# A change to a kernel

A Trainium2 kernel in raw Bass. Each change is traced through the code before it is run; then its result is given, and at the end why.

## The inputs

From the reference program:

~~~python
kernel_name = 'mk_hybrid_d4_jaxref_r8_e2a317'
~~~

The reference program's inputs, by name, type and shape:

~~~text
L0_attn_a_x: float32 [4, 512, 128]
L0_attn_a_rms1_w: float32 [128]
L0_attn_a_rms2_w: float32 [128]
L0_attn_a_in_proj_w: float32 [512, 128]
L0_attn_a_conv_w: float32 [256, 4]
L0_attn_a_conv_b: float32 [256]
L0_attn_a_x_proj_w: float32 [40, 256]
L0_attn_a_dt_proj_w: float32 [256, 8]
L0_attn_a_dt_proj_b: float32 [256]
L0_attn_a_A_log: float32 [256, 16]
L0_attn_a_D_skip: float32 [256]
L0_attn_a_out_proj_w: float32 [128, 256]
L0_attn_a_fc1_w: float32 [256, 128]
L0_attn_a_fc1_b: float32 [256]
L0_attn_a_fc2_w: float32 [256, 256]
L0_attn_a_fc2_b: float32 [256]
L0_attn_a_fc3_w: float32 [128, 256]
L0_attn_a_fc3_b: float32 [128]
L0_attn_b_Wq: float32 [128, 128]
L0_attn_b_bq: float32 [128]
L0_attn_b_Wk: float32 [128, 128]
L0_attn_b_bk: float32 [128]
L0_attn_b_Wv: float32 [128, 128]
L0_attn_b_bv: float32 [128]
L0_attn_b_Wo: float32 [128, 128]
L0_attn_b_bo: float32 [128]
L0_ffn_weight: float32 [128, 128]
L0_ffn_alpha: float32 [1]
L0_ffn_bias: float32 [128]
L1_attn_a_Wq: float32 [128, 128]
L1_attn_a_Wk: float32 [128, 128]
L1_attn_a_Wv: float32 [128, 128]
L1_attn_a_Wo: float32 [128, 128]
L1_attn_a_bo: float32 [128]
L1_attn_b_Wq: float32 [16, 128, 64]
L1_attn_b_Wk: float32 [16, 128, 64]
L1_attn_b_Wv: float32 [16, 128, 64]
L1_attn_b_Wp: float32 [1024, 128]
L1_attn_b_bp: float32 [128]
L1_ffn_k0: bool [256, 512]
L1_ffn_k1: bool [512, 512]
L1_ffn_k2: bool [512, 128]
L1_ffn_s0: float32 []
L1_ffn_s1: float32 []
L1_ffn_s2: float32 []
L2_attn_a_WQ: float32 [128, 128]
L2_attn_a_WK: float32 [128, 128]
L2_attn_a_WV: float32 [128, 128]
L2_attn_b_Wq: float32 [128, 128]
L2_attn_b_bq: float32 [128]
L2_attn_b_Wk: float32 [128, 128]
L2_attn_b_bk: float32 [128]
L2_attn_b_Wv: float32 [128, 128]
L2_attn_b_bv: float32 [128]
L2_attn_b_Wo: float32 [128, 128]
L2_attn_b_bo: float32 [128]
L2_ffn_gate_w: float32 [128, 8]
L2_ffn_gate_b: float32 [8]
L2_ffn_w1: float32 [8, 128, 512]
L2_ffn_b1: float32 [8, 512]
L2_ffn_w2: float32 [8, 512, 128]
L2_ffn_b2: float32 [8, 128]
L3_attn_a_norm_w: float32 [128]
L3_attn_a_norm_b: float32 [128]
L3_attn_a_W_in: float32 [128, 512]
L3_attn_a_conv_w: float32 [256, 4]
L3_attn_a_conv_b: float32 [256]
L3_attn_a_x_proj_w: float32 [256, 33]
L3_attn_a_dt_w: float32 [256]
L3_attn_a_dt_b: float32 [256]
L3_attn_a_A_log: float32 [256, 16]
L3_attn_a_D: float32 [256]
L3_attn_a_W_out: float32 [256, 128]
L3_attn_b_Wq: float32 [128, 128]
L3_attn_b_bq: float32 [128]
L3_attn_b_Wk: float32 [128, 128]
L3_attn_b_bk: float32 [128]
L3_attn_b_Wv: float32 [128, 128]
L3_attn_b_bv: float32 [128]
L3_attn_b_W1: float32 [128, 128]
L3_attn_b_b1: float32 [128]
L3_attn_b_W2: float32 [128, 16]
L3_attn_b_b2: float32 [16]
L3_ffn_w_gate: int32 [384, 128]
L3_ffn_w_up: int32 [384, 128]
L3_ffn_w_down: int32 [128, 384]
~~~

## The kernel

This version passes the check below. Parts that the changes do not touch are left out, as marked.

~~~python
from contextlib import ExitStack
import concourse.bass as bass
from concourse import mybir
P = 128
BATCH = 4
T = 512
NB = 2
H = 16
DH = P // H
KT = T // P
DI = 2 * P
NS = 16
E = 8
# ... lines 14 to 19 left out
SLOTS = (2 * NB * T + E * (P - 1)) // P
WIDE = 144
# ... lines 22 to 51 left out
    def sem(self, name):
        s = self.sem_ctx.enter_context(self.nc.semaphore(f"{self.name}_{name}"))
        self.sems.append(s)
        return s
# ... lines 56 to 72 left out
    def __init__(self, st, mean_bank, var_bank, out=None):
# ... lines 74 to 106 left out
def prepare(g, x_dram, wd, cut):
    nc = g.nc
    with Stage(g, "prep") as st:
# ... lines 110 to 116 left out
        with nc.Block() as block:
            @block.sync
            def _(sp):
# ... lines 120 to 125 left out
                part = SLOTS * WIDE
# ... lines 127 to 162 left out
def ternary_ffn(g, name):
    with Stage(g, name) as st:
        ln = Norm(st, (0, 1), (2, 3))
        out_ready, added = st.sem("out_ready"), st.sem("added")
        with g.nc.Block() as block:
# ... lines 168 to 172 left out
            def _(pe):
                ln.tensor(pe)
                for b in range(NB):
                    pe.wait_ge(ln.done, b + 1)
                    pe.matmul(g.ps[:, 4 + b, :], g.tern[:, :], g.xn[:, b, :], start=True, stop=True).then_inc(out_ready, 1)
# ... lines 178 to 181 left out
            def _(dve):
                ln.vector(dve)
                for b in range(NB):
                    dve.wait_ge(out_ready, b + 1)
                    dve.scalar_tensor_tensor(out=g.xs[:, b, :], in0=g.ps[:, 4 + b, :], scalar=g.w("f0_b"), in1=g.xs[:, b, :],
                                             op0=ALU.add, op1=ALU.add).then_inc(added, 1)
def connection_ffn(g, name):
# ... lines 189 to 192 left out
    with Stage(g, name) as st:
# ... lines 194 to 198 left out
        x_part, x_rest, y_part, y_rest, hidden, whole_in, hi, rest_in, mid, lo, out_ready, added = (
            st.sem(n) for n in ("x_part", "x_rest", "y_part", "y_rest", "hidden", "whole_in", "hi", "rest_in", "mid", "lo", "out_ready", "added"))
# ... lines 201 to 209 left out
        with g.nc.Block() as block:
# ... lines 211 to 214 left out
            def _(pe):
                ln.tensor(pe)
                for b in range(NB):
                    for p in range(PARTS):
                        pe.wait_ge((x_part, y_part)[b], p + 1)
                        for f in range(FT):
                            mm = pe.matmul(g.ps[:, 4 * b + f, :], w0[:, f * P:(f + 1) * P], xc[:, b, p, :], start=(p == 0), stop=(p == PARTS - 1))
                            if p == PARTS - 1:
                                mm.then_inc(hidden, 1)
# ... lines 224 to 227 left out
                for k in range(FT):
                    for p in range(PARTS):
                        wait_part(k, p)
                        for f in range(FT):
                            mm = pe.matmul(g.ps[:, f, :], w1[:, k * FF + f * P:k * FF + (f + 1) * P], h[:, 0, 0, k, p, :],
                                           start=(k == 0 and p == 0), stop=(k == FT - 1 and p == PARTS - 1))
                            if k == FT - 1 and p == PARTS - 1:
                                mm.then_inc(hidden, 1)
# ... lines 236 to 238 left out
                for f in range(FT):
# ... lines 240 to 243 left out
                    mm.then_inc(hidden, 1)
                for b in range(NB):
# ... lines 246 to 251 left out
                    mm.then_inc(out_ready, 1)
            @block.scalar
            def _(act):
                ln.scalar(act)
                for n in range(2 * TILES):
                    layer, b, f = tile(n)
                    act.wait_ge(hidden, n + 1)
# ... lines 259 to 271 left out
            def _(dve):
                ln.vector(dve)
                dve.wait_ge(ln.done, 1)
                split_x(dve, 0, x_part, x_rest)
                def leave(n):
                    layer, b, f = tile(n)
                    dve.wait_ge(whole_in, n + 1)
                    if n >= DEEP:
                        dve.wait_ge(lo, n - DEEP + 1)
                    dve.tensor_tensor(rest[:, n % DEEP, :], whole[:, n % DEEP, :], h[:, layer, b, f, 0, :], ALU.subtract).then_inc(rest_in, 1)
                leave(0)
                for n in range(2 * TILES):
                    layer, b, f = tile(n)
                    if n + 1 < 2 * TILES and (n + 1) % FT:
                        leave(n + 1)
                    dve.wait_ge(mid, n + 1)
                    dve.tensor_tensor(h[:, layer, b, f, 2, :], rest[:, n % DEEP, :], h[:, layer, b, f, 1, :], ALU.subtract).then_inc(lo, 1)
                    if n + 1 < 2 * TILES and (n + 1) % FT == 0:
                        leave(n + 1)
                for b in range(NB):
                    dve.wait_ge(out_ready, b + 1)
                    dve.scalar_tensor_tensor(out=g.xs[:, b, :], in0=g.ps[:, 4 * b, :], scalar=g.w("f1_s", 2, 1), in1=g.xs[:, b, :],
                                             op0=ALU.mult, op1=ALU.add).then_inc(added, 1)
def gated_ffn(g, name, x_dram=None, out_dram=None, i=None):
    NH = HID // P
    wg, wu, wd = g.gated[:, 0:HID], g.gated[:, HID:2 * HID], g.gated[:, 2 * HID:]
    with Stage(g, name) as st:
        ln = Norm(st, (0, 4), (1, 5))
        th = st.sb("th", [P, NB, NH, T])
        gate_ready, tanh_ready, half, up_ready = st.sem("gate_ready"), st.sem("tanh_ready"), st.sem("half"), st.sem("up_ready")
        act_ready, out_ready, added = st.sem("act_ready"), st.sem("out_ready"), st.sem("added")
        stored, x_loaded = st.sem("stored"), st.sem("x_loaded")
        last = out_dram is not None
        result = g.xn if last else g.xs
        with g.nc.Block() as block:
            @block.sync
            def _(sp):
                st.clear_spent(sp)
                if last:
                    for b in range(NB):
                        sp.wait_ge(added, b + 1)
                        sp.dma_start(out_dram[bass.ds(i * NB + b, 1), :, :].rearrange("b p t -> (b p) t"), g.xn[:, b, :]).then_inc(stored, 16)
                        sp.dma_start(g.xs[:, b, :], x_dram[bass.ds(NB + b - i * NB, 1), :, :].rearrange("b p t -> (b p) t")).then_inc(x_loaded, 16)
                    sp.wait_ge(stored, 16 * NB)
                    sp.wait_ge(x_loaded, 16 * NB)
            @block.tensor
            def _(pe):
                ln.tensor(pe)
                for b in range(NB):
                    pe.wait_ge(ln.done, b + 1)
                    for f in range(NH):
                        mm = pe.matmul(g.ps[:, 4 * b + f, :], wg[:, f * P:(f + 1) * P], g.xn[:, b, :], start=True, stop=True)
                    mm.then_inc(gate_ready, 1)
                for b in range(NB):
                    pe.wait_ge(half, b + 1)
                    for f in range(NH):
                        mm = pe.matmul(g.ps[:, 4 * b + f, :], wu[:, f * P:(f + 1) * P], g.xn[:, b, :], start=True, stop=True)
                    mm.then_inc(up_ready, 1)
                for b in range(NB):
                    pe.wait_ge(act_ready, b + 1)
                    for f in range(NH):
                        mm = pe.matmul(g.ps[:, 4 * b + 3, :], wd[:, f * P:(f + 1) * P], th[:, b, f, :], start=(f == 0), stop=(f == NH - 1))
                    mm.then_inc(out_ready, 1)
            @block.scalar
            def _(act):
                ln.scalar(act)
                for b in range(NB):
                    act.wait_ge(gate_ready, b + 1)
                    act.activation(th[:, b, :, :], g.ps[:, 4 * b:4 * b + NH, :], ACT.Tanh, scale=0.5).then_inc(tanh_ready, 1)
            @block.vector
            def _(dve):
                ln.vector(dve)
                for b in range(NB):
                    dve.wait_ge(tanh_ready, b + 1)
                    dve.scalar_tensor_tensor(out=th[:, b, :, :], in0=th[:, b, :, :], scalar=1.0, in1=g.ps[:, 4 * b:4 * b + NH, :],
                                             op0=ALU.add, op1=ALU.mult).then_inc(half, 1)
                for b in range(NB):
                    dve.wait_ge(up_ready, b + 1)
                    dve.wait_ge(half, b + 1)
                    dve.scalar_tensor_tensor(out=th[:, b, :, :], in0=th[:, b, :, :], scalar=0.5, in1=g.ps[:, 4 * b:4 * b + NH, :],
                                             op0=ALU.mult, op1=ALU.mult).then_inc(act_ready, 1)
                for b in range(NB):
                    dve.wait_ge(out_ready, b + 1)
# ... lines 355 to 362 stand in the diff
        ln = Norm(st, (4, 5), (6, 7))
        lg = st.sb("lg", [P, NT, E])
        hit = st.sb("hit", [P, NT, E])
        picks_of = st.sb("picks_of", [P, 2, NT, E])
        top = st.sb("top", [P, NT, 1])
        mask = st.sb("mask", [P, NT, E], BF16)
        below = st.sb("below", [P, P], BF16)
        ones = st.sb("ones", [P, E])
        count = st.sb("count", [P, E])
        over = st.sb("over", [P, E, E])
        tiles_of = st.sb("tiles_of", [P, E])
        end = st.sb("end", [P, E])
        base = st.sb("base", [P, E])
        limit = st.sb("limit", [P, E])
        place = st.sb("place", [P, NT, E])
        taken = st.sb("taken", [P, 2, NT, E])
        slot_f = st.sb("slot_f", [P, 2 * NT])
        slot = st.sb("slot", [P, 2 * NT], U32)
        past = st.sb("past", [P, SLOTS, E])
        start = st.sb("start", [P, SLOTS, E])
        expert_f = st.sb("expert_f", [P, SLOTS])
        expert_of = st.sb("expert_of", [P, SLOTS], I32)
        last = st.sb("last", [P, SLOTS])
        valid = st.sb("valid", [P, SLOTS])
        spare = st.sb("spare", [P, SLOTS])
        row_f = st.sb("row_f", [P, SLOTS])
        row = st.sb("row", [P, SLOTS], U32)
        tok = st.sb("tok", [P, 2, NT, WIDE])
        xg = st.sb("xg", [P, SLOTS, WIDE])
        away = st.sb("away", [P, AHEAD, 2 * NT])
        lane = st.sb("lane", [P, AHEAD, NT])
        where = st.sb("where", [P, 2, NT, P])
        xt = st.sb("xt", [P, 2, max(GROUPS), P])
        wall = st.sb("wall", [P, E, SET])
        wsel = st.sb("wsel", [P, 3, SET])
        h = st.sb("h", [P, 2, FT, P])
        y = st.sb("y", [P, SLOTS, P])
        back = st.sb("back", [P, NT, 2, P])
        both = st.sb("both", [P, NT, P])
        mask_t = st.sb("mask_t", [E, NT, P])
        b2_t = st.sb("b2_t", [E, P])
        gate_ready, picks, mask_ready = st.sem("gate_ready"), st.sem("picks"), st.sem("mask_ready")
        cleared, tri_ready, ones_ready, ids = (st.sem(n) for n in ("cleared", "tri_ready", "ones_ready", "ids"))
        counted, ranked, layout, slots_ready, plan = (st.sem(n) for n in ("counted", "ranked", "layout", "slots_ready", "plan"))
# ... lines 407 to 419 stand in the diff
        counts = g.ps[:, 2, 0:NT * E].rearrange("p (t e) -> p t e", e=E)
        ranks = g.ps[:, 1, 0:NT * E].rearrange("p (t e) -> p t e", e=E)
        with g.nc.Block() as block:
            @block.sync
            def _(sp):
                st.clear_spent(sp)
# ... lines 426 to 438 stand in the diff
            @block.tensor
            def _(pe):
                ln.tensor(pe)
                for b in range(NB):
                    pe.wait_ge(ln.done, b + 1)
                    for t in range(KT):
                        mm = pe.matmul(gate[:, b * KT + t, :], g.xn[:, b, t * P:(t + 1) * P], g.w("e2_gw"), start=True, stop=True)
                mm.then_inc(gate_ready, 1)
                for b in range(NB):
                    for t in range(KT):
                        mm = pe.transpose(g.ps[:, 6 + b, t * P:(t + 1) * P], g.xn[:, b, t * P:(t + 1) * P], g.w("ident"))
                    mm.then_inc(tok_turned, 1)
                pe.transpose(g.ps[0:E, 3, 0:P], g.w("e2_b2"), g.w("ident")).then_inc(b2_turned, 1)
                pe.wait_ge(mask_ready, 1)
                flat = mask.rearrange("p t e -> p (t e)")
                pe.matmul(g.ps[:, 2, 0:NT * E], g.cb[:, ONES:ONES + P], flat, start=True, stop=True).then_inc(counted, 1)
                pe.wait_ge(tri_ready, 1)
                pe.matmul(g.ps[:, 1, 0:NT * E], below[:, :], flat, start=True, stop=False)
                for j in range(1, NT):
                    mm = pe.matmul(g.ps[:, 1, j * E:NT * E], g.cb[:, ONES:ONES + P], flat[:, 0:(NT - j) * E], start=False, stop=(j == NT - 1))
                mm.then_inc(ranked, 1)
                pe.wait_ge(tok_in, 2 * NB)
                for b in range(NB):
                    for t in range(b * KT, (b + 1) * KT):
                        at = (t - b * KT) * P
                        pe.matmul(g.ps[0:E, 6 + b, at:at + P], picks_of[:, 0, t, :], g.w("ident"), start=True, stop=False)
                        mm = pe.matmul(g.ps[0:E, 6 + b, at:at + P], picks_of[:, 1, t, :], g.w("ident"), start=False, stop=True)
                    mm.then_inc(mask_turned, 1)
                def gather(k):
                    pe.wait_ge(where_ready, k + 1)
                    if k >= 2:
                        pe.wait_ge(x_in, k - 1)
                    for t in range(NT):
                        mm = pe.matmul(g.ps[:, 4 + k % 2, 0:P], tok[:, 0, t, 0:P], where[:, k % 2, t, :], start=(t == 0), stop=(t == NT - 1))
                    mm.then_inc(x_turned, 1)
                def turn(k):
                    pe.wait_ge(group_in[k], 16)
                    pe.wait_ge(x_in, k - 1)
                    for j in range(GROUPS[k]):
                        mm = pe.transpose(g.ps[:, 4 + k % 2, j * P:(j + 1) * P], xg[:, first_of[k] + j, 0:P], g.w("ident"))
                    mm.then_inc(x_turned, 1)
                def hidden_products(n):
                    pe.wait_ge(chosen, n + 1)
                    k = group_of[n]
                    if n == first_of[k]:
                        pe.wait_ge(x_in, k + 1)
                    if n >= 2:
                        pe.wait_ge(relu, n - 1)
                    for f in range(FT):
                        mm = pe.matmul(g.ps[:, n % 2, f * P:(f + 1) * P], wsel[:, n % 3, f * P:(f + 1) * P],
                                       xt[:, k % 2, n - first_of[k], :], start=True, stop=True)
                    mm.then_inc(hidden, 1)
                def results(n):
                    pe.wait_ge(relu, n + 1)
                    if n >= 2:
                        pe.wait_ge(y_in, n - 1)
                    for f in range(FT):
                        mm = pe.matmul(g.ps[:, 2 + n % 2, 0:P], h[:, n % 2, f, :], wsel[:, n % 3, FF + f * P:FF + (f + 1) * P],
                                       start=(f == 0), stop=(f == FT - 1))
                    mm.then_inc(out_ready, 1)
                gather(0)
                gather(1)
                hidden_products(0)
                for n in range(AHEAD - 1):
                    if n + 2 < AHEAD:
                        gather(n + 2)
                    hidden_products(n + 1)
                    results(n)
                results(AHEAD - 1)
                turn(AHEAD)
                hidden_products(AHEAD)
                for n in range(AHEAD, SLOTS):
                    if n == first_of[group_of[n]] and group_of[n] + 1 < groups:
                        turn(group_of[n] + 1)
                    if n + 1 < SLOTS:
                        hidden_products(n + 1)
                    results(n)
                pe.wait_ge(b2_in, 1)
                pe.wait_ge(mask_in, NB)
                for c in range(NT // 2):
# ... lines 519 to 527 left out
            def _(act):
                ln.scalar(act)
                for b in range(NB):
                    act.wait_ge(tok_turned, b + 1)
                    act.wait_ge(cleared, 1)
                    for k in range(2):
                        act.activation(tok[:, k, b * KT:(b + 1) * KT, 0:P], g.ps[:, 6 + b, :].rearrange("p (t c) -> p t c", c=P), ACT.Copy).then_inc(tok_in, 1)
# ... lines 535 to 539 left out
                def x_copy(k):
                    act.wait_ge(x_turned, k + 1)
                    if k >= 2:
                        act.wait_ge(hidden, first_of[k - 1])
                    act.activation(xt[:, k % 2, 0:GROUPS[k], :], g.ps[:, 4 + k % 2, 0:GROUPS[k] * P].rearrange("p (t c) -> p t c", c=P), ACT.Copy).then_inc(x_in, 1)
                def choose(n):
                    if n >= 3:
                        act.wait_ge(out_ready, n - 2)
                    e = act.value_load(expert_of[0:1, n:n + 1], min_val=0, max_val=E - 1)
                    act.activation(wsel[:, n % 3, :], wall.rearrange("p e c -> p (e c)")[:, bass.ds(e * SET, SET)], ACT.Copy).then_inc(chosen, 1)
                act.wait_ge(experts_ready, 1)
                act.wait_ge(expert_in, 16 * 2 * E)
# ... lines 552 to 556 left out
                for n in range(AHEAD):
                    if n + 2 < AHEAD:
# ... lines 559 to 562 left out
                x_copy(AHEAD)
                for n in range(AHEAD, SLOTS):
                    if n == first_of[group_of[n]] and group_of[n] + 1 < groups:
                        x_copy(group_of[n] + 1)
                    if n + 2 < SLOTS:
                        choose(n + 2)
            @block.vector
            def _(dve):
# ... lines 571 to 614 left out
                dve.tensor_tensor(away[:, :, :], bcast(slot_f[:, :], 1, AHEAD), bcast(g.w("e2_step", 0, AHEAD), 2, 2 * NT), ALU.subtract).then_inc(lane_step, 1)
# ... lines 616 to 620 left out
                dve.tensor_tensor(past[:, :, :], tile_no, bcast(end[:, :], 1, SLOTS), ALU.is_ge).then_inc(plan, 1)
# ... lines 622 to 627 left out
                def place_tokens(k):
                    if k == 0:
                        dve.wait_ge(lanes_ready, 1)
                    if k >= 2:
                        dve.wait_ge(x_turned, k - 1)
                    dve.tensor_tensor(where[:, k % 2, :, :], bcast(lane[:, k, :], 2, P), bcast(g.w("e2_lane"), 1, NT), ALU.is_equal).then_inc(where_ready, 1)
                place_tokens(0)
                place_tokens(1)
                dve.tensor_tensor(start[:, :, :], tile_no, bcast(base[:, :], 1, SLOTS), ALU.is_ge).then_inc(plan, 1)
                dve.scalar_tensor_tensor(out=limit[:, :], in0=base[:, :], scalar=float(P), in1=count[:, :], op0=ALU.mult, op1=ALU.add).then_inc(plan, 1)
                dve.wait_ge(plan, 4)
                dve.tensor_tensor(start[:, :, :], start[:, :, :], past[:, :, :], ALU.subtract).then_inc(plan, 1)
                dve.wait_ge(plan, 5)
                dve.tensor_tensor(start[:, :, :], start[:, :, :], bcast(limit[:, :], 1, SLOTS), ALU.mult).then_inc(plan, 1)
                dve.wait_ge(plan, 6)
                dve.tensor_reduce(last[:, :], start[:, :, :], AX.X, ALU.add).then_inc(plan, 1)
                dve.wait_ge(plan, 7)
                dve.tensor_tensor(valid[:, :], g.w("e2_slot"), last[:, :], ALU.is_lt).then_inc(plan, 1)
                dve.tensor_scalar(spare[:, :], g.w("e2_slot"), float(2 * NB * T), None, ALU.add).then_inc(plan, 1)
                dve.wait_ge(plan, 9)
                dve.tensor_tensor(row_f[:, :], spare[:, :], valid[:, :], ALU.mult).then_inc(plan, 1)
                dve.wait_ge(plan, 10)
                dve.tensor_tensor(spare[:, :], spare[:, :], row_f[:, :], ALU.subtract).then_inc(rows_plan, 1)
                def rows_of(k):
                    if k < AHEAD:
                        a, z = 0, AHEAD
                        dve.wait_ge(ids_in, 16)
                        dve.wait_ge(rows_plan, 1)
                    else:
                        a, z = first_of[k], first_of[k + 1]
                        dve.wait_ge(group_in[k], 16)
                    dve.tensor_tensor(row_f[:, a:z], xg[:, a:z, P], valid[:, a:z], ALU.mult).then_inc(rows_step, 1)
                    dve.wait_ge(rows_step, max(k - AHEAD + 1, 0) + 1)
                    dve.tensor_tensor(row[:, a:z], row_f[:, a:z], spare[:, a:z], ALU.add).then_inc(rows_ready, 1)
                def relus(n):
                    dve.wait_ge(hidden, n + 1)
                    if n >= 2:
                        dve.wait_ge(out_ready, n - 1)
                    for f in range(FT):
                        ins = dve.tensor_scalar(h[:, n % 2, f, :], g.ps[:, n % 2, f * P:(f + 1) * P], wsel[:, n % 3, 2 * FF + f:2 * FF + f + 1], 0.0,
                                                ALU.add, ALU.max)
                    ins.then_inc(relu, 1)
                def take_result(n):
                    dve.wait_ge(out_ready, n + 1)
                    dve.tensor_copy(y[:, n, :], g.ps[:, 2 + n % 2, 0:P]).then_inc(y_in, 1)
                place_tokens(2)
                relus(0)
                for n in range(AHEAD - 1):
                    if n + 3 < AHEAD:
                        place_tokens(n + 3)
                    relus(n + 1)
                    take_result(n)
                take_result(AHEAD - 1)
                rows_of(0)
                rows_of(AHEAD)
                relus(AHEAD)
                for n in range(AHEAD, SLOTS):
                    if n + 1 == first_of[group_of[n] + 1] and group_of[n] + 1 < groups:
                        rows_of(group_of[n] + 1)
                    if n + 1 < SLOTS:
                        relus(n + 1)
                    take_result(n)
                for c in range(NT // 2 + 2):
                    if c < NT // 2:
                        dve.wait_ge(back_in[c], 16)
                        dve.tensor_tensor(both[:, 2 * c:2 * c + 2, :], back[:, 2 * c:2 * c + 2, 0, :], back[:, 2 * c:2 * c + 2, 1, :], ALU.add).then_inc(summed, 1)
                    if c >= 2:
                        dve.wait_ge(total, c - 1)
                        b, at = (c - 2) // 2, (c - 2) % 2 * 2 * P
                        dve.tensor_tensor(g.xs[:, b, at:at + 2 * P], g.xs[:, b, at:at + 2 * P], g.ps[:, 4 + c - 2, 0:2 * P], ALU.add).then_inc(added, 1)
            @block.gpsimd
            def _(pool):
                pool.memset(tok.rearrange("p k t w -> p (k t) w")[:, :, P:WIDE], 0.0).then_inc(cleared, 1)
                pool.memset(ones[:, :], 1.0).then_inc(ones_ready, 1)
                pool.tensor_copy(below[:, :], g.w("tri_t")).then_inc(tri_ready, 1)
                pool.wait_ge(cleared, 1)
                pool.tensor_copy(tok.rearrange("p k t w -> p (k t) w")[:, :, P], g.w("e2_id")).then_inc(ids, 1)
                pool.tensor_copy(wall[:, :, 2 * FF:SET], g.w("e2_b1").rearrange("p (e f) -> p e f", f=FT)).then_inc(ids, 1)
                pool.wait_ge(ids, 2)
                pool.wait_ge(slots_ready, 1)
                for b in range(NB):
# ... lines 709 to 723 stand in the diff
    N = NB * KT
    blocks = [(0, t) for t in range(KT)] + [(1, t) for t in reversed(range(KT))]
    width = lambda n: (blocks[n][1] + 1) * P
    with Stage(g, name) as st:
        ln = Norm(st, (0, 1), (2, 3))
        q = st.sb("q", [P, NB, T])
        k = st.sb("k", [P, NB, T])
        v = st.sb("v", [P, NB, KT, P])
        later = st.sb("later", [P, T])
        none = st.sb("none", [P, 2, T])
        s = st.sb("s", [P, 3, T])
        pr = st.sb("pr", [P, 3, T])
        prt = st.sb("prt", [P, 2, KT, P])
        m = st.sb("m", [P, N])
        neg = st.sb("neg", [P, N])
        total = st.sb("total", [P, N])
        inv = st.sb("inv", [P, N])
        proj, q_in, k_in, v_in, later_in = (st.sem(n) for n in ("proj", "q_in", "k_in", "v_in", "later_in"))
        score, found, masked, max_ready, neg_ready, prob, inverse, norm = (
            st.sem(n) for n in ("score", "found", "masked", "max_ready", "neg_ready", "prob", "inverse", "norm"))
        turned, turned_in, out_ready, added = (st.sem(n) for n in ("turned", "turned_in", "out_ready", "added"))
        q_bank, k_bank, v_bank, score_bank = (4, 2), (5, 3), (6, 7), (0, 1, 4)
        def out(n):
            b, t = blocks[n]
            return g.ps[:, 7 if n == N - 1 else 5 + b, t * P:(t + 1) * P]
        with g.nc.Block() as block:
            @block.sync
            def _(sp):
                st.clear_spent(sp)
            @block.tensor
            def _(pe):
                ln.tensor(pe)
                for b in range(NB):
                    pe.wait_ge(ln.done, b + 1)
                    pe.matmul(g.ps[:, q_bank[b], :], g.w("s2_wq"), g.xn[:, b, :], start=True, stop=True).then_inc(proj, 1)
                    pe.matmul(g.ps[:, k_bank[b], :], g.w("s2_wk"), g.xn[:, b, :], start=True, stop=True).then_inc(proj, 1)
                    for t in range(KT):
                        mm = pe.matmul(g.ps[:, v_bank[b], t * P:(t + 1) * P], g.xn[:, b, t * P:(t + 1) * P], g.w("s2_wv"), start=True, stop=True)
                    mm.then_inc(proj, 1)
                def scores(n):
                    b, t = blocks[n]
                    pe.wait_ge(q_in, b + 1)
                    pe.wait_ge(k_in, b + 1)
                    if n >= 3:
                        pe.wait_ge(masked, n - 2)
                    pe.matmul(g.ps[:, score_bank[n % 3], 0:width(n)], q[:, b, t * P:(t + 1) * P], k[:, b, 0:width(n)],
                              start=True, stop=True).then_inc(score, 1)
                def turns(n):
                    pe.wait_ge(norm, n + 1)
                    if n >= 2:
                        pe.wait_ge(turned_in, n - 1)
                    else:
                        pe.wait_ge(q_in if n == 0 else k_in, 2)
                    for j in range(blocks[n][1] + 1):
                        mm = pe.transpose(g.ps[:, 2 + n % 2, j * P:(j + 1) * P], pr[:, n % 3, j * P:(j + 1) * P], g.w("ident"))
                    mm.then_inc(turned, 1)
                def values(n):
                    b, t = blocks[n]
                    pe.wait_ge(v_in, b + 1)
                    pe.wait_ge(turned_in, n + 1)
                    for j in range(t + 1):
                        mm = pe.matmul(out(n), v[:, b, j, :], prt[:, n % 2, j, :], start=(j == 0), stop=(j == t))
                    mm.then_inc(out_ready, 1)
                for n in range(3):
                    scores(n)
                for n in range(N):
                    turns(n)
                    if n + 3 < N:
                        scores(n + 3)
                    if n >= 1:
                        values(n - 1)
                values(N - 1)
            @block.scalar
            def _(act):
                ln.scalar(act)
                for b in range(NB):
                    act.wait_ge(proj, 3 * b + 1)
                    act.activation(q[:, b, :], g.ps[:, q_bank[b], :], ACT.Copy, scale=scale).then_inc(q_in, 1)
                    act.wait_ge(proj, 3 * b + 3)
                    act.activation(v[:, b, :, :], g.ps[:, v_bank[b], :].rearrange("p (t c) -> p t c", c=P), ACT.Copy).then_inc(v_in, 1)
# ... lines 804 to 809 left out
                def take_turned(n):
                    act.wait_ge(turned, n + 1)
                    if n >= 2:
                        act.wait_ge(out_ready, n - 1)
# ... lines 814 to 821 left out
            def _(dve):
# ... lines 823 to 850 left out
                for n in range(N):
# ... lines 852 to 854 left out
                    if n == KT + 1:
                        dve.wait_ge(out_ready, KT)
                        dve.tensor_tensor(g.xs[:, 0, :], g.xs[:, 0, :], g.ps[:, 5, :], ALU.add).then_inc(added, 1)
                dve.wait_ge(out_ready, N - 1)
                dve.tensor_tensor(g.xs[:, 1, P:T], g.xs[:, 1, P:T], g.ps[:, 6, P:T], ALU.add).then_inc(added, 1)
                dve.wait_ge(out_ready, N)
# ... lines 861 to 864 left out
def linear_attention(g, name):
    NT = NB * KT
    BY_DVE = 4
    with Stage(g, name) as st:
# ... lines 869 to 883 left out
        kv, kv_in, att, att_in, att_copy, att_cut, num, out_in, out_ready, added = (
            st.sem(n) for n in ("kv", "kv_in", "att", "att_in", "att_copy", "att_cut", "num", "out_in", "out_ready", "added"))
# ... lines 886 to 888 left out
        with g.nc.Block() as block:
# ... lines 890 to 894 left out
            def _(pe):
# ... lines 896 to 936 left out
                for i in range(NT):
# ... lines 938 to 975 left out
                    if i == 5:
                        pe.wait_ge(out_in, KT)
                        pe.wait_ge(z_in, 2)
                        pe.matmul(g.ps[:, 0, :], g.w("l1_wo"), o[:, 0, :], start=True, stop=True).then_inc(out_ready, 1)
# ... lines 980 to 982 left out
                pe.matmul(g.ps[:, 1, :], g.w("l1_wo"), o[:, 1, :], start=True, stop=True).then_inc(out_ready, 1)
# ... lines 984 to 1058 left out
            def _(dve):
# ... lines 1060 to 1088 left out
                for i in range(NT):
# ... lines 1090 to 1109 left out
                    if i == 6:
                        dve.wait_ge(out_ready, 1)
# ... lines 1112 to 1114 left out
                dve.wait_ge(out_ready, 2)
                dve.scalar_tensor_tensor(out=g.xs[:, 1, :], in0=g.ps[:, 1, :], scalar=g.w("l1_bo"), in1=g.xs[:, 1, :],
                                         op0=ALU.add, op1=ALU.add).then_inc(added, 1)
def mamba(g, name, w, variant):
# ... lines 1119 to 1130 left out
    st = Stage(g, name)
    with st:
# ... lines 1133 to 1151 left out
        inv_var, again, again_log, again_r, x_mid, x_in, pads = (
            st.sem(n) for n in ("inv_var", "again", "again_log", "again_r", "x_mid", "x_in", "pads"))
# ... lines 1154 to 1159 left out
        y_steps, y_ready, y_first, out_ready, added, resid = (st.sem(n) for n in ("y_steps", "y_ready", "y_first", "out_ready", "added", "resid"))
# ... lines 1161 to 1170 left out
        with g.nc.Block() as block:
# ... lines 1172 to 1175 left out
            def _(pe):
                ln.tensor(pe)
                def convolve(b, f):
                    pe.wait_ge(x_in, b + 1)
# ... lines 1180 to 1260 left out
                for b in range(NB):
# ... lines 1262 to 1268 left out
                    mm.then_inc(out_ready, 1)
# ... lines 1270 to 1454 left out
            def _(dve):
# ... lines 1456 to 1460 left out
                for b in range(NB):
# ... lines 1462 to 1465 left out
                    if variant == 0:
                        ins.then_inc(x_in, 1)
                    else:
                        ins.then_inc(x_mid, 1)
                        dve.wait_ge(x_mid, b + 1)
                        dve.tensor_scalar(dst, dst, g.w("m3_nb"), None, ALU.add).then_inc(x_in, 1)
# ... lines 1472 to 1552 left out
                if variant == 0:
                    for b in range(NB):
                        dve.wait_ge(out_ready, b + 1)
# ... lines 1556 to 1567 left out
                else:
                    for b in range(NB):
                        dve.wait_ge(out_ready, b + 1)
# ... lines 1571 to 1578 left out
def narrow_attention(g, name, w, causal, scale):
    LEAD = 33 if causal else 28
    LAG = 4 if causal else 3
    UN = NB * 4
    SLOTS = 8 * UN
# ... lines 1584 to 1587 left out
    AHEAD = 2
    HALF = P // 2
    ONES_PAIR = 1.0 + 0x3F80 / 2.0 ** 23
    with Stage(g, name) as st:
# ... lines 1592 to 1611 left out
        filled, first_q, first_k, more_q, more_k, sent, stacked, first_k_in = (
            st.sem(n) for n in ("filled", "first_q", "first_k", "more_q", "more_k", "sent", "stacked", "first_k_in"))
# ... lines 1614 to 1633 left out
        with g.nc.Block() as block:
            @block.sync
            def _(sp):
# ... lines 1637 to 1659 left out
                for u in range(UN):
                    send_max(u)
                    if u + AHEAD < UN:
                        if u + AHEAD == 4:
                            sp.wait_ge(sent, 2 * SENDS)
                        for x in range(2):
                            load(sp, u + AHEAD, x, stacked)
                        sp.wait_ge(stacked, (u + AHEAD) * LOADS + LOADS // 2)
                    if u < 2:
                        sp.wait_ge(cut_pool, PARTS)
                        for j in range(len(Q_PART)):
                            send(sp, 1, u, j, 0, 4, sent)
                    sp.wait_ge(m_rows, 64 * (u + 1))
            @block.tensor
            def _(pe):
# ... lines 1675 to 1749 left out
                for s in range(SLOTS):
# ... lines 1751 to 1766 left out
                for n in range((SLOTS - 1 - LAG) // 2 + 1, 4 * UN):
# ... lines 1768 to 1776 left out
            def _(act):
# ... lines 1778 to 1795 left out
                for s in range(SLOTS):
# ... lines 1797 to 1805 left out
            def _(pool):
# ... lines 1807 to 1844 left out
                if causal:
                    zero_fill = pool.to_reg(0.0)
                    cut_max(1)
                    for s in range(SLOTS):
# ... lines 1849 to 1855 left out
            def _(dve):
# ... lines 1857 to 1911 left out
                for s in range(SLOTS):
# ... lines 1913 to 1929 left out
def wide_attention(g, name):
    PAIRS = H // 2
    UN = NB * PAIRS
    STEPS = UN * KT
    scale = HE ** -0.5
    with Stage(g, name) as st:
# ... lines 1936 to 1949 left out
        inverse, spread, spread_in, pv, at_ready, out_ready, added = (
            st.sem(n) for n in ("inverse", "spread", "spread_in", "pv", "at_ready", "out_ready", "added"))
# ... lines 1952 to 1957 left out
        with g.nc.Block() as block:
# ... lines 1959 to 1969 left out
            def _(pe):
# ... lines 1971 to 2026 left out
                def output(b):
# ... lines 2028 to 2039 left out
                    mm.then_inc(out_ready, 1)
# ... lines 2041 to 2116 left out
            def _(dve):
# ... lines 2118 to 2129 left out
                def output(b):
                    dve.wait_ge(out_ready, b + 1)
# ... lines 2132 to 2153 left out
def relu_attention(g, name):
    UN = NB * 4
    XS = 2 * NB
    AFTER = 5
    with Stage(g, name) as st:
# ... lines 2159 to 2180 left out
        turned, turned_in, hidden, hid_in, zraw, z_in, z_mean, z_c, z_sq, z_var, z_log, z_std, k_ready, q_ready, q_sq = (
            st.sem(n) for n in ("turned", "turned_in", "hidden", "hid_in", "zraw", "z_in", "z_mean", "z_c", "z_sq", "z_var", "z_log", "z_std", "k_ready", "q_ready", "q_sq"))
# ... lines 2183 to 2201 left out
        with g.nc.Block() as block:
# ... lines 2203 to 2206 left out
            def _(pe):
# ... lines 2208 to 2228 left out
                def hide(x):
# ... lines 2230 to 2232 left out
                    pe.matmul(g.ps[:, HIDDEN[x], :], g.w("r3_w1"), rt[:, x % 2, :], start=True, stop=True).then_inc(hidden, 1)
# ... lines 2234 to 2321 left out
            def _(act):
# ... lines 2323 to 2329 left out
                def take_turned(x):
                    act.wait_ge(turned, x + 1)
                    if x >= 2:
                        act.wait_ge(hidden, x - 1)
                    act.activation(rt[:, x % 2, :], g.ps[:, TURNED[x], :], ACT.Copy).then_inc(turned_in, 1)
                def gelu(x):
                    act.wait_ge(hidden, x + 1)
# ... lines 2337 to 2525 left out
def network(nc, x_dram, wd, experts, boold, intd, out_dram, cols, cut):
    ctx = ExitStack()
    with ctx:
# ... lines 2529 to 2542 left out
        g.slots = nc.dram_tensor("slots", [SLOTS * P, WIDE], F32, kind="Internal").ap()
        g.rows = nc.dram_tensor("rows", [2 * NB * T + SLOTS * P, P], F32, kind="Internal").ap()
# ... lines 2545 to 2572 left out
def _pack(inp):
# ... lines 2574 to 2674 left out
    put("e2_tile", over(np.arange(SLOTS, dtype=f)))
    put("e2_slot", (r[:, None] + 128 * np.arange(SLOTS)[None, :]).astype(f))
# ... lines 2677 to 2726 left out
~~~

## The check

Each version is built for the chip and then run in the instruction-level simulator with its race detector on. The run must end, and the outputs must be finite and agree with the reference within bounds. A version can fail by a data race, a semaphore race, a deadlock, NaN or inf, wrong values, a read of memory that it has not written, or a refusal by the build. The simulator fills memory that was never written with NaN and refuses most reads of bytes that still belong to an earlier tile.

## Change 1, to the kernel above

~~~diff
--- before.py
+++ after.py
@@ -355,8 +355,8 @@
                     dve.tensor_tensor(result[:, b, :], g.xs[:, b, :], g.ps[:, 4 * b + 3, :], ALU.add).then_inc(added, 1)
 def expert_ffn(g, name):
     NT = NB * KT
-    AHEAD = 5
-    GROUPS = (1,) * AHEAD + (1, 2, 4, 4, 4, 3)
+    AHEAD = 6
+    GROUPS = (1,) * AHEAD + (1, 2, 4, 4, 4, 2)
     first_of = [sum(GROUPS[:k]) for k in range(len(GROUPS) + 1)]
     group_of = [k for k in range(len(GROUPS)) for _ in range(GROUPS[k])]
     with Stage(g, name) as st:
@@ -407,13 +407,14 @@
         experts_ready, rows_plan, rows_step = st.sem("experts_ready"), st.sem("rows_plan"), st.sem("rows_step")
         tok_turned, tok_in, mask_turned, mask_in, b2_turned, b2_in = (
             st.sem(n) for n in ("tok_turned", "tok_in", "mask_turned", "mask_in", "b2_turned", "b2_in"))
-        expert_in, sent, x_turned, x_in = (st.sem(n) for n in ("expert_in", "sent", "x_turned", "x_in"))
+        sent, returned = [st.sem(f"sent{k}") for k in range(2)], [st.sem(f"returned{k}") for k in range(2)]
+        expert_in, x_turned, x_in = (st.sem(n) for n in ("expert_in", "x_turned", "x_in"))
         lane_step, lanes_ready, where_ready = st.sem("lane_step"), st.sem("lanes_ready"), st.sem("where_ready")
         ids_in = st.sem("ids_in")
         groups = len(GROUPS)
         group_in = [st.sem(f"group_in{k}") for k in range(groups)]
-        chosen, hidden, relu, out_ready, y_in, rows_ready, returned = (
-            st.sem(n) for n in ("chosen", "hidden", "relu", "out_ready", "y_in", "rows_ready", "returned"))
+        chosen, hidden, relu, out_ready, y_in, rows_ready = (
+            st.sem(n) for n in ("chosen", "hidden", "relu", "out_ready", "y_in", "rows_ready"))
         back_in = [st.sem(f"back_in{c}") for c in range(NT // 2)]
         summed, total, added = st.sem("summed"), st.sem("total"), st.sem("added")
         gate = g.ps[:, 0, 0:NT * E].rearrange("p (t e) -> p t e", e=E)
@@ -426,13 +427,15 @@
                 for e in range(E):
                     sp.dma_start(wall[:, e, 0:FF], g.experts[0, :, e * FF:(e + 1) * FF]).then_inc(expert_in, 16)
                     sp.dma_start(wall[:, e, FF:2 * FF], g.experts[1, :, e * FF:(e + 1) * FF]).then_inc(expert_in, 16)
-                sp.wait_ge(sent, 16 * 2 * NT)
+                for k in range(2):
+                    sp.wait_ge(sent[k], 16 * NT)
                 for k in range(AHEAD, groups):
                     a, z = first_of[k] * P, first_of[k + 1] * P
                     sp.dma_start(xg[:, first_of[k]:first_of[k + 1], :], g.slots[a:z, :].rearrange("(t p) w -> p t w", p=P)).then_inc(group_in[k], 16)
                     if k == AHEAD:
                         sp.dma_start(xg[:, 0:AHEAD, P:WIDE], g.slots[0:AHEAD * P, P:WIDE].rearrange("(t p) w -> p t w", p=P)).then_inc(ids_in, 16)
-                sp.wait_ge(returned, 16 * SLOTS)
+                for k in range(2):
+                    sp.wait_ge(returned[k], 16 * ((SLOTS + 1 - k) // 2))
                 for c in range(NT // 2):
                     rows = g.rows[4 * c * P:4 * (c + 1) * P, :].rearrange("(t p k) c -> p t k c", p=P, k=2)
                     sp.dma_start(back[:, 2 * c:2 * c + 2, :, :], rows).then_inc(back_in[c], 16)
@@ -709,15 +712,20 @@
                     pool.wait_ge(tok_in, 2 * b + 2)
                     for t in range(b * KT, (b + 1) * KT):
                         for k in range(2):
+                            if t >= 1:
+                                pool.wait_ge(sent[k], 16 * t)
                             pool.indirect_dma_start(g.slots[:, :], bass.IndirectOffsetOnAxis(ap=slot[:, k * NT + t:k * NT + t + 1], axis=0),
-                                                    tok[:, k, t, :], None).then_inc(sent, 16)
+                                                    tok[:, k, t, :], None).then_inc(sent[k], 16)
                 for n in range(SLOTS):
                     pool.wait_ge(rows_ready, 1 if n < AHEAD else group_of[n] - AHEAD + 2)
                     pool.wait_ge(y_in, n + 1)
+                    if n >= 2:
+                        pool.wait_ge(returned[n % 2], 16 * (n // 2))
                     pool.indirect_dma_start(g.rows[:, :], bass.IndirectOffsetOnAxis(ap=row[:, n:n + 1], axis=0),
-                                            y[:, n, :], None).then_inc(returned, 16)
-                pool.wait_ge(sent, 16 * 2 * NT)
-                pool.wait_ge(returned, 16 * SLOTS)
+                                            y[:, n, :], None).then_inc(returned[n % 2], 16)
+                for k in range(2):
+                    pool.wait_ge(sent[k], 16 * NT)
+                    pool.wait_ge(returned[k], 16 * ((SLOTS + 1 - k) // 2))
                 pool.dma_reset()
 def single_head_attention(g, name):
     scale = P ** -0.5
~~~

### Trace

1. Hunks in order.
- Constants: `AHEAD` 5 to 6, last entry of `GROUPS` 3 to 2. Touches `away`, `lane`, `first_of`, `group_of`, `group_in`, `xg` ranges, `xt` halves and banks 4/5.
- Semaphores: `sent` and `returned` become lists of two; the other names keep their creation.
- Sync block: waits on `sent[k]` for `16 * NT`, and on `returned[k]` for `16 * ((SLOTS + 1 - k) // 2)`.
- Pool block: a wait before each scatter from `tok` to `g.slots` from t = 1, a wait before each scatter from `y` to `g.rows` from n = 2, and split final waits before `dma_reset`.

2. Group sizes. `SLOTS` = (2·2·512 + 8·127) // 128 = 3064 // 128 = 23. The new sum is 6 + 1 + 2 + 4 + 4 + 4 + 2 = 23. `first_of` = 0,1,2,3,4,5,6,7,9,13,17,21,23; `groups` = 12; `group_in` gets 12 semaphores. `max(GROUPS)` stays 4, so `xt` keeps its shape and a group fills at most 4·128 = 512 fp32, one bank.

3. Space. `away` grows by 16·4 = 64 bytes and `lane` by 8·4 = 32 bytes per partition. Growth is small. Semaphores grow by three; the printed list of this stage gives 57 besides those of `Norm`. The Trainium skill's overview gives 256 per core; the allocation of neighbouring stages is left out, but 57 plus a norm's worth is far below it.

4. Constants for the sixth tile. `away` subtracts `bcast(g.w("e2_step", 0, AHEAD), 2, 2 * NT)`, now six columns. Does `e2_step` hold six? The `put` for it is left out. The call names a start and a count, whereas `g.w("e2_lane")` and `g.w("e2_slot")` name none, so a slice of a longer constant is suggested, not proved. This stays open. The lines turning `away` into `lane` are also left out; the printed shapes follow `AHEAD`.

5. Scatters of tokens. For t = 0 neither k waits. At t = 1, k = 0 the wait is `sent[0]` >= 16; exactly one DMA (t = 0) has incremented `sent[0]`. At t = 4 the wait is 64 with four earlier DMAs; at t = 7 it is 112 with seven. The final value is 8·16 = 128 = `16 * NT`. Could a later DMA help meet an earlier wait? The next DMA on `sent[k]` is issued only after the wait for the previous one, so at most one is in flight per semaphore. That meets the DMA page's warning in the Trainium skill on two in-flight DMAs sharing a semaphore.

6. Does a pool wait block its own source? The wait for t needs only DMA t−1, already issued, and a DMA waits on nothing after issue. At the b boundary, `pool.wait_ge(tok_in, 2 * b + 2)` depends on ScalarE copies that wait for `tok_turned` and `cleared`, neither behind a scatter. No cycle.

7. Sync reads of `g.slots`. It waits `sent[0]` >= 128 and `sent[1]` >= 128, all sixteen scatters. Then k = 6 loads `xg[:, 6:7, :]`, followed by `xg[:, 0:6, P:WIDE]` with `ids_in`; k = 7 loads 7:9; k = 11 loads 21:23. These ranges are disjoint, and each has its own semaphore. Padding rows of `g.slots` rest on the fill in `prepare`, sized by `part = SLOTS * WIDE`; its lines are left out, but `SLOTS` has not changed. The newly read piece, ids of tile 5, was inside the range read before as group 5.

8. Scatters of results. n = 2 waits `returned[0]` >= 16 after n = 0; n = 3 waits `returned[1]` >= 16 after n = 1; n = 11 waits `returned[1]` >= 80 after 1,3,5,7,9; n = 22 waits `returned[0]` >= 176 after the eleven evens 0..20. Totals: evens 12, formula (24 // 2) = 12; odds 11, formula (23 // 2) = 11. Sync and Pool final waits therefore match 192 and 176, and the `back` loads start with every row landed.

9. `row` readiness. `rows_of(0)` covers 0:6 after `ids_in`, rows_step target max(−5, 0) + 1 = 1. `rows_of(6)` covers 6:7, target 2. In the loop, n = 6 calls `rows_of(7)`, n = 8 calls 8, 12 calls 9, 16 calls 10, 20 calls 11 (target 7); n = 22 makes none. Pool waits 1 for n < 6, 2 for n = 6, 3 for n = 7 and 8, and 7 for n = 21 and 22. Seven calls give seven increments. Exact.

10. Early tiles on TensorE. gather 0, gather 1, hidden 0; then trips n = 0..3 issue gathers 2..5, trip 4 issues none, and hidden 1..5 with results 0..4 follow. `gather(5)` waits `where_ready` 6 and `x_in` 4, so `x_copy(3)` has emptied bank 5. VectorE calls `place_tokens` 0, 1, 2, then 3, 4, 5 in trips 0..2. `place_tokens(5)` waits `x_turned` 4, so `gather(3)` has read `where[:, 1]`. It sits before `relus(3)`, while TensorE issues `gather(3)` in trip 1 before `hidden_products(2)`. No loop of waits.

11. Parity at the switch. `turn(6)` uses bank 4 and waits `x_in` 5, so `x_copy(4)` has emptied it; `gather(5)` used bank 5. `x_copy(6)` writes `xt[:, 0]`, last used by tile 4, and waits `hidden` >= `first_of[5]` = 5, exactly tile 4's product. `turn(7)` uses bank 5 and waits `x_in` 6. `x_copy(8)` waits `hidden` >= 7, freeing group 6's half. `turn(11)` is issued at n = 17, bank 5, waiting `x_in` 10; `x_copy(11)` waits `hidden` >= `first_of[10]` = 17, the end of group 9. Both `turn(11)` and `x_copy(11)` handle two tiles, matching 21 and 22.

12. Deadlock at the switch? VectorE reaches `rows_of(0)` after `take_result(5)`; that needs `results(5)`, which needs `relus(5)`, issued in trip 4. `rows_of(0)` needs `ids_in`, which needs only the scatters of step 5. `turn(6)` needs `group_in[6]`, from the same source. `rows_of(6)` precedes `relus(6)`, and `turn(6)` and `hidden_products(6)` do not depend on `relus(6)`. The ScalarE trips 0..5 are partly left out; the printed guard `if n + 2 < AHEAD` has the same form as the other engines. `choose(7)` needs `out_ready` 5, given by `results(4)` before `turn(6)`. No cycle in the printed lines.

13. Result buffers. `hidden_products(n)` on bank n%2 waits `relu` n−1, `results(n)` on bank 2 + n%2 waits `y_in` n−1; neither depends on `AHEAD`. At the tail, banks 4 and 5 are reused for the sums after `hidden_products(21)` has waited `x_in` 12, the last copy. `pool.dma_reset()` comes after both pairs of full counts, so no scatter is in flight then.

14. Weighing. Every count of the split semaphores is exact and has one in-flight DMA per semaphore; all group indices close at 23. The riskiest new access is the sixth column of `e2_step`, whose packing is left out; if it were short, wrong values would follow. The riskiest printed access is the read of `g.rows` into `back`, closed by `sp.wait_ge(returned[k], 16 * ((SLOTS + 1 - k) // 2))`. The forecast is a pass.

Verdict before the run: it passes the check (chance of passing: 87 in 100).

### Result

The version passed the check.

## Why change 1 passed

A near version failed with a semaphore race:

~~~text
SemaphoreRace: Pool (I-9067) waits for semaphore $179 L2f_sent >= 16, which can be met by Pool (I-9061) (incremented it to 16) and also by Pool (I-9064) (incremented it to 32): on hardware the wait may pass after either.
~~~

From that version to this one:

~~~diff
--- before.py
+++ after.py
@@ -408,11 +408,12 @@
         tok_turned, tok_in, mask_turned, mask_in, b2_turned, b2_in = (
             st.sem(n) for n in ("tok_turned", "tok_in", "mask_turned", "mask_in", "b2_turned", "b2_in"))
-        expert_in, sent, x_turned, x_in = (st.sem(n) for n in ("expert_in", "sent", "x_turned", "x_in"))
+        sent, returned = [st.sem(f"sent{k}") for k in range(2)], [st.sem(f"returned{k}") for k in range(2)]
+        expert_in, x_turned, x_in = (st.sem(n) for n in ("expert_in", "x_turned", "x_in"))
         lane_step, lanes_ready, where_ready = st.sem("lane_step"), st.sem("lanes_ready"), st.sem("where_ready")
         ids_in = st.sem("ids_in")
         groups = len(GROUPS)
         group_in = [st.sem(f"group_in{k}") for k in range(groups)]
-        chosen, hidden, relu, out_ready, y_in, rows_ready, returned = (
-            st.sem(n) for n in ("chosen", "hidden", "relu", "out_ready", "y_in", "rows_ready", "returned"))
+        chosen, hidden, relu, out_ready, y_in, rows_ready = (
+            st.sem(n) for n in ("chosen", "hidden", "relu", "out_ready", "y_in", "rows_ready"))
         back_in = [st.sem(f"back_in{c}") for c in range(NT // 2)]
         summed, total, added = st.sem("summed"), st.sem("total"), st.sem("added")
@@ -427,5 +428,6 @@
                     sp.dma_start(wall[:, e, 0:FF], g.experts[0, :, e * FF:(e + 1) * FF]).then_inc(expert_in, 16)
                     sp.dma_start(wall[:, e, FF:2 * FF], g.experts[1, :, e * FF:(e + 1) * FF]).then_inc(expert_in, 16)
-                sp.wait_ge(sent, 16 * 2 * NT)
+                for k in range(2):
+                    sp.wait_ge(sent[k], 16 * NT)
                 for k in range(AHEAD, groups):
                     a, z = first_of[k] * P, first_of[k + 1] * P
@@ -433,5 +435,6 @@
                     if k == AHEAD:
                         sp.dma_start(xg[:, 0:AHEAD, P:WIDE], g.slots[0:AHEAD * P, P:WIDE].rearrange("(t p) w -> p t w", p=P)).then_inc(ids_in, 16)
-                sp.wait_ge(returned, 16 * SLOTS)
+                for k in range(2):
+                    sp.wait_ge(returned[k], 16 * ((SLOTS + 1 - k) // 2))
                 for c in range(NT // 2):
                     rows = g.rows[4 * c * P:4 * (c + 1) * P, :].rearrange("(t p k) c -> p t k c", p=P, k=2)
@@ -710,15 +713,18 @@
                     for t in range(b * KT, (b + 1) * KT):
                         for k in range(2):
-                            if 2 * t + k >= 2:
-                                pool.wait_ge(sent, 16 * (2 * t + k - 1))
+                            if t >= 1:
+                                pool.wait_ge(sent[k], 16 * t)
                             pool.indirect_dma_start(g.slots[:, :], bass.IndirectOffsetOnAxis(ap=slot[:, k * NT + t:k * NT + t + 1], axis=0),
-                                                    tok[:, k, t, :], None).then_inc(sent, 16)
+                                                    tok[:, k, t, :], None).then_inc(sent[k], 16)
                 for n in range(SLOTS):
                     pool.wait_ge(rows_ready, 1 if n < AHEAD else group_of[n] - AHEAD + 2)
                     pool.wait_ge(y_in, n + 1)
+                    if n >= 2:
+                        pool.wait_ge(returned[n % 2], 16 * (n // 2))
                     pool.indirect_dma_start(g.rows[:, :], bass.IndirectOffsetOnAxis(ap=row[:, n:n + 1], axis=0),
-                                            y[:, n, :], None).then_inc(returned, 16)
-                pool.wait_ge(sent, 16 * 2 * NT)
-                pool.wait_ge(returned, 16 * SLOTS)
+                                            y[:, n, :], None).then_inc(returned[n % 2], 16)
+                for k in range(2):
+                    pool.wait_ge(sent[k], 16 * NT)
+                    pool.wait_ge(returned[k], 16 * ((SLOTS + 1 - k) // 2))
                 pool.dma_reset()
 def single_head_attention(g, name):
~~~

The riskiest place is the new throttle before each Pool scatter. The near version kept one `sent` and waited `pool.wait_ge(sent, 16 * (2 * t + k - 1))`. At t = 1, k = 0 that is `sent >= 16` with two scatters already issued. The message names that wait (I-9067) and two increments that can meet it, I-9061 to 16 and I-9064 to 32.

The rule comes from the message: a wait must not be satisfiable by an increment that it does not count and that is ordered neither after the wait nor after the increments it counts. The Trainium skill's DMA page gives the hardware reason: each of the 16 engines posts its own +1, so two DMAs in flight on one semaphore can fill a count between them.

The passing version uses `sent[k]` with `pool.wait_ge(sent[k], 16 * t)`. Before scatter t on that semaphore exactly t scatters have been issued, so the wait needs all of them, and one at most is in flight. `returned[n % 2]` with `16 * (n // 2)` does the same: at n = 22 it waits for 176 after eleven even scatters.

The kernel before the change shared `sent` too, but waited only for the full `16 * 2 * NT`, which no subset can reach. In the near version an early pass would only loosen the throttle, since its full waits before the readers stayed; any effect on a chip is not run.

The trace in hindsight. The forecast was right. Step 5 decided it: one DMA at most in flight per semaphore, tied to the skill's warning; step 8 did the same for `returned`, with totals of 192 and 176. Recounted: `SLOTS` 23, 57 semaphores in the printed list, seven `rows_of` calls.

Step 4 left open whether `e2_step` holds a sixth usable column, and how `away` becomes `lane`; the pass settles both for the simulator. Step 7 rested on the left-out fill in `prepare`, step 12 on ScalarE lines partly left out, and step 13 on the left-out final products.

To carry over. When waits are added between DMAs that share a semaphore, compare each waited count with all increments already issued on it: a count below that total can be met by different DMAs, unless those beyond the count are ordered after the ones it counts. Splitting the semaphore so that each wait asks for everything issued on it keeps two DMAs in flight.
